# A change to a kernel

A Trainium2 kernel in raw Bass. Each change is traced through the code before it is run; then its result is given, and at the end why.

## The inputs

The reference program's inputs, by name, type and shape:

~~~text
x: float32 [32, 64, 1024]
itok_B_0_15: int32 [32]
L0_cond_weights: float32 [16, 64, 64]
L0_ffn_w: float32 [1024, 1024]
L0_ffn_b: float32 [1024]
L1_cond_weights: float32 [16, 64, 64]
L1_ffn_q_weight: int32 [1024, 1024]
L1_ffn_q_scale: float32 [16384]
L1_ffn_bias: float32 [1024]
L1_ffn_lora_A: float32 [8, 1024]
L1_ffn_lora_B: float32 [1024, 8]
~~~

## The kernel

This version passes the check below. Parts that the changes do not touch are left out, as marked.

~~~python
from contextlib import ExitStack
import numpy as np
import concourse.bass as bass
from concourse import mybir
F32 = mybir.dt.float32
F32R = mybir.dt.float32r
I32 = mybir.dt.int32
I8 = mybir.dt.int8
ALU = mybir.AluOpType
ACT = mybir.ActivationFunctionType
P = 128
BANK = 512
# ... lines 13 to 25 left out
        for _ in range(200):
# ... lines 27 to 46 left out
def build(nc, x, itok, mix0, w0, b0, mix1, q_weight, q_scale, b1, lora_a, lora_b, out):
    B, C, T = x.shape
# ... lines 49 to 51 left out
    NT = B * C // P
    KB = T // P
    NH = T // BANK
    HB = KB // NH
    ND = KB * NH
# ... lines 57 to 60 left out
    SP = 3
    NM = 4
# ... lines 63 to 69 stand in the diff
    out_v = out.rearrange("(t s) c f -> t (s c) f", s=2)
    w0_v = w0.rearrange("(k p) o -> k p o", p=P)
    q_v = q_weight.rearrange("(h o p) (k i) -> h k p o i", h=NH, p=P, i=P)
    scale_v = q_scale.rearrange("(o p g) -> p o g", p=P, g=G)
    lora_b_v = lora_b.rearrange("(o p) r -> p o r", p=P)
# ... lines 75 to 104 stand in the diff
        def ps(name, shape):
            return ctx.enter_context(nc.psum_tensor(name, shape, F32))
        def sem(name):
            return ctx.enter_context(nc.semaphore(name))
        X = sb("X", [P, XS, T], F32)
        hh = sb("hh", [P, 2, KB, P], F32R)
        hl = sb("hl", [P, 2, KB, P], F32R)
        ys = sb("ys", [P, F, BANK], F32)
        col_scale = sb("col_scale", [P, T], F32)
        bias = sb("bias", [P, T], F32)
        mix = sb("mix", [P, NM, P], F32)
        loraA = sb("loraA", [P, T], F32R)
# ... lines 117 to 124 stand in the diff
        side_n = sb("side_n", [P, BANK], F32)
        b_raw = sb("b_raw", [P, KB, R], F32)
# ... lines 127 to 134 stand in the diff
        with ExitStack() as first_use:
            w_in = sb("w_in", [P, KB, T], F32, first_use)
            h23 = sb("h23", [P, 2, 2, KB, P], F32R, first_use)
            a_in = sb("a_in", [P, T], F32, first_use)
# ... lines 139 to 149 stand in the diff
            return hh[:, g % 2, :, :]
        def low(g):
            if g in (2, 3):
                return h23[:, 1, g - 2, :, :]
            return hl[:, g % 2, :, :]
        def x_of(g):
            if g < F:
                return x_first[:, g, :]
            return X[:, g % XS, :]
        def half(g, n):
            return x_of(g)[:, n * BANK:(n + 1) * BANK]
        def side(o, part):
            places = {A12: (0, 0), A11: (0, 1), S2: (1, 0), S3: (1, 1)}
# ... lines 163 to 170 stand in the diff
        acc = ps("acc", [P, F, BANK])
        spare = ps("spare", [P, 2, BANK])
        wT = acc[:, 3, :].rearrange("p (b c) -> p b c", b=HB)
        wT_flat = acc[:, 3, :]
# ... lines 175 to 181 stand in the diff
            return turned(g, h).rearrange("p b c -> p (b c)")
        def flat(h):
# ... lines 184 to 186 left out
        s_xin = [sem(f"s_xin{k}") for k in range(XS)]
        s_spill = [sem(f"s_spill{t}") for t in range(F)]
        s_left = [sem(f"s_left{k}") for k in range(XS)]
        s_win = [sem(f"s_win{i}") for i in range(NH * KB)]
# ... lines 191 to 200 left out
        s_xT = sem("s_xT")
        s_hh = sem("s_hh")
        s_hl = sem("s_hl")
        s_acc = sem("s_acc")
        s_ys = sem("s_ys")
        s_xb = sem("s_xb")
# ... lines 207 to 211 left out
        s_c21 = sem("s_c21")
# ... lines 213 to 229 left out
        s_line = sem("s_line")
        s_max = sem("s_max")
# ... lines 232 to 251 stand in the diff
            if g < F:
                eng.wait_ge(s_x0[g], 16)
# ... lines 254 to 261 stand in the diff
            return max(a for a in range(NTK) if TAKES[a][1] == tile and TAKES[a][2] is not None
                       and n in (None, TAKES[a][2]))
        block = ctx.enter_context(nc.Block())
        @block.sync
        def _(sp):
            def load_x(g):
                if g < F:
                    sp.dma_start(x_of(g), x_v[g]).then_inc(s_x0[g], 16)
                    return
                if g // XS > 1:
                    sp.wait_ge(s_left[g % XS], left_count(g - XS))
                src = out_v[g - NT] if g >= NT else x_v[g]
                sp.dma_start(x_of(g), src).then_inc(s_xin[g % XS], 16)
            def load_mix(g):
                need(sp, s_xT, NH * (g - NM + 1))
                table = mix1 if g >= NT else mix0
                for s in range(2):
                    c = sp.value_load(tok[0:1, 2 * (g % NT) + s:2 * (g % NT) + s + 1],
                                      min_val=0, max_val=NCOND - 1)
                    sp.dma_start(mix[s * C:(s + 1) * C, g % NM, s * C:(s + 1) * C],
                                 table[bass.ds(c, 1)].rearrange("a c d -> c (a d)")
                                 ).then_inc(s_mix[g % NM], 16)
            def load_q(d):
                k, n = PIECES[d]
                need(sp, s_qmid, d - 1)
                sp.dma_start(q_raw[:, d % 2, :, :], q_v[n, k]).then_inc(s_qin[d % 2], 16)
# ... lines 288 to 299 stand in the diff
            sp.dma_start(tok[:, :], itok.rearrange("(a b) -> a b", a=1)).then_inc(s_tok, 16)
            load_x(0)
            sp.wait_ge(s_tok, 16)
            sp.wait_ge(s_fill, 1)
            load_mix(0)
            load_x(1)
            load_mix(1)
            load_x(2)
            load_mix(2)
            load_x(3)
            load_mix(3)
            for k in range(KB):
                sp.dma_start(w_raw(k, 1), w0_v[k][:, BANK:T]).then_inc(s_win[KB + k], 16)
            sp.dma_start(bias[:, :], b0.rearrange("(a f) -> a f", a=1).to_broadcast([P, T])
                         ).then_inc(s_b0, 16)
            sp.wait_ge(s_fill, 4)
            for r in range(4):
                sp.dma_start(a_raw[32 * r:32 * r + R, :], lora_a).then_inc(s_ain, 16)
            load_q(0)
            load_q(1)
            sp.dma_start(scales[:, :, :], scale_v).then_inc(s_scales, 16)
# ... lines 321 to 328 left out
            for g in range(F, NT):
# ... lines 330 to 333 left out
                if g == F:
                    for t in range(F):
                        spill(t)
                else:
                    spill(g - 1)
                    load_x(g + 3)
# ... lines 340 to 357 stand in the diff
                store_half(NP - 1, tile, n)
            for t in range(F):
                sp.wait_ge(s_spill[t], 16)
            for k in range(XS):
                g = max(g for g in range(F, LAST + 1) if g % XS == k)
                sp.wait_ge(s_left[k], left_count(g))
        @block.gpsimd
        def _(pool):
            def add_bias(g):
                arrived(pool, g)
                pool.wait_ge(s_b1 if g >= NT else s_b0, 16)
                pool.wait_ge(s_xT, NH * (g + 1))
                pool.tensor_tensor(x_of(g), x_of(g), bias[:, :], ALU.add).then_inc(s_xb, 1)
            def result_half(q):
                t, n = q % F, q // F
                pool.wait_ge(s_xb, t + 1)
                pool.wait_ge(s_ys, q + 1)
                pool.tensor_tensor(half(t, n), half(t, n), ys[:, t, :], ALU.add).then_inc(s_res0, 1)
            def result(g):
                pool.wait_ge(s_xb, g + 1)
                pool.wait_ge(s_ys, NH * (g + 1))
                at = NH * g % F
                pool.tensor_tensor(x_of(g), x_of(g),
                                   ys[:, at:at + NH, :].rearrange("p a f -> p (a f)"), ALU.add
                                   ).then_inc(s_res0, NH)
            def sums(n, start, stop):
                cols = slice(n * BANK, (n + 1) * BANK)
                for j in range(start, stop):
                    pool.wait_ge(s_abs, n * KB + j + 1)
                    if j == 1:
                        pool.tensor_tensor(col_scale[:, cols], w_raw(ABS[0], n), w_raw(ABS[1], n),
                                           ALU.add).then_inc(s_sum, 1)
                    else:
                        pool.wait_ge(s_sum, n * (KB - 1) + j - 1)
                        pool.tensor_tensor(col_scale[:, cols], col_scale[:, cols],
                                           w_raw(ABS[j], n), ALU.add).then_inc(s_sum, 1)
            def weight(d):
# ... lines 395 to 397 left out
                pool.tensor_tensor(lev, lev, side_n[:, :], ALU.subtract).then_inc(s_lev, 1)
                pool.wait_ge(s_lev, d + 1)
                sc = scales[:, n * HB:(n + 1) * HB, 2 * k:2 * k + 2].unsqueeze(3).to_broadcast(
                    [P, HB, 2, P // 2])
                lev4 = lev.rearrange("p (o g i) -> p o g i", o=HB, g=2)
                pool.tensor_tensor(lev4, lev4, sc, ALU.mult).then_inc(s_wn, 1)
            def weights_of(m):
# ... lines 405 to 421 stand in the diff
                pool.tensor_tensor(side(o, 1).rearrange("p b c -> p (b c)"), plain(i),
                                   side(o, 0).rearrange("p b c -> p (b c)").bitcast(F32), ALU.subtract
# ... lines 424 to 432 stand in the diff
            pool.affine_select(out=ident[:, :], in_=ident[:, :], compare_op=ALU.not_equal, fill=1.0,
                               base=0, pattern=[[-1, P]], channel_multiplier=1).then_inc(s_ident, 1)
            sums(0, 1, KB)
            add_bias(0)
            sums(1, 1, 4)
            add_bias(1)
            sums(1, 4, KB)
# ... lines 440 to 444 left out
            pool.tensor_tensor(loraA[64:P, :], a_raw[64:P, :], loraA[64:P, :].bitcast(F32),
                               ALU.subtract).then_inc(s_al, 1)
# ... lines 447 to 452 left out
            add_bias(3)
# ... lines 454 to 458 left out
            weights_of(5)
            add_bias(F)
# ... lines 461 to 490 stand in the diff
        def _(act):
            def high_x(g, h):
                act.wait_ge(s_xT, NH * g + h + 1)
                if g >= F and h == 0:
                    act.wait_ge(s_acc, F + g - 3 if g < F + 2 else NH * (g - 1))
                act.activation(high(g)[:, h * HB:(h + 1) * HB, :], turned(g, h), ACT.Copy
                               ).then_inc(s_hh, 1)
            def signs(n, k):
# ... lines 499 to 502 left out
                act.wait_ge(s_sign, n * len(SIGNED) + SIGNED.index(k) + 1)
            def absolute(n, k):
                if k in BOTH:
                    act.wait_ge(s_T0, n * KB + k + 1)
# ... lines 507 to 511 left out
            def lines(start, stop):
                for u in range(start, stop):
                    d, number = divmod(u, 2 * NL + 1)
                    parity = d % 2
                    number -= 1
                    if number < 0:
                        act.wait_ge(s_qin[parity], 16 * (d // 2 + 1))
                        need(act, s_line, 2 * NL * (d - 1))
                        act.activation(q_mid[:, parity, :],
                                       q_raw[:, parity, :, :].rearrange("p o i -> p (o i)"), ACT.Copy,
                                       bias=-float(NF4_ZERO)).then_inc(s_qmid, 1)
                        continue
                    sign, j = divmod(number, NL)
                    slope, offset = (above, below)[sign][j]
                    if number == 0:
                        act.wait_ge(s_qmid, d + 1)
                    if j == 0 and sign == 0:
                        need(act, s_wT, d - SP + 1)
                        dst = side_p[:, d % SP, :]
                    elif j == 0:
                        need(act, s_lev, d)
                        dst = side_n[:, :]
                    else:
                        c = NC * sign + j - 1
                        need(act, s_max, 2 * NC * d + c - LR + 1)
                        if d == 0:
                            act.wait_ge(s_T0, NH * KB)
# ... lines 539 to 589 stand in the diff
                               ).then_inc(s_sideh, 1)
            def copy_product(p):
                act.wait_ge(s_prod, NPR * p + 2)
                if p == 0:
                    act.wait_ge(s_res0, NH * NT)
# ... lines 595 to 603 stand in the diff
                high_A(p, A22, 1)
            act.dma_start(b_raw[:, :, :], lora_b_v).then_inc(s_bin, 16)
            for k in range(KB):
                act.dma_start(w_raw(k, 0), w0_v[k][:, 0:BANK]).then_inc(s_win[k], 16)
# ... lines 608 to 641 left out
            absolute(1, 6)
# ... lines 643 to 649 stand in the diff
                    for h in range(NH):
                        act.wait_ge(s_bT, h + 1)
                        act.activation(loraB[:, h * BANK:(h + 1) * BANK], flat(h), ACT.Copy
                                       ).then_inc(s_loraB, 1)
# ... lines 654 to 671 stand in the diff
                dve.wait_ge(s_hh, NH * g + h + 1)
                blocks = slice(h * HB, (h + 1) * HB)
                dve.tensor_tensor(low(g)[:, blocks, :], turned(g, h),
                                  high(g)[:, blocks, :].bitcast(F32), ALU.subtract
                                  ).then_inc(s_hl, 1)
            def ternary(n, k):
                i = n * KB + k
                if k in SIGNED:
                    dve.wait_ge(s_abs, n * KB + ABS.index(k) + 1)
                else:
                    dve.wait_ge(s_win[i], 16)
                    need(dve, s_T0, i - 1)
                    dve.tensor_scalar(spare[:, i % 2, :], w_raw(k, n), -THRESHOLD, None, ALU.is_le
                                      ).then_inc(s_neg, 1)
                    dve.wait_ge(s_neg, n * len(BOTH) + BOTH.index(k) + 1)
                dve.scalar_tensor_tensor(T0[:, n, k, :], w_raw(k, n), THRESHOLD, spare[:, i % 2, :],
                                         ALU.is_ge, ALU.mult if k in SIGNED else ALU.subtract
                                         ).then_inc(s_T0, 1)
# ... lines 690 to 695 stand in the diff
                                  col_scale[:, n * BANK:(n + 1) * BANK], ALU.mult).then_inc(s_ys, 1)
            def maxima(start, stop):
                for v in range(start, stop):
                    d, c = divmod(v, 2 * NC)
                    sign, j = divmod(c, NC)
                    dst = side_n[:, :] if sign else side_p[:, d % SP, :]
                    dve.wait_ge(s_line, 2 * NL * d + NL * sign + j + 2)
                    if j == 0:
                        ins = dve.scalar_tensor_tensor(dst, dst, 0.0, spare[:, c % LR, :],
                                                       ALU.max, ALU.max)
                    else:
# ... lines 707 to 747 stand in the diff
                    dve.wait_ge(s_c21, p + 1)
                    dve.wait_ge(s_xT, NH * (g + 2))
                    ins = dve.tensor_tensor(plain(1), turned_flat(g + 1, 1), plain(0), ALU.add)
                if i == 2:
                    dve.wait_ge(s_S, 4 * p + 1)
                    ins = dve.tensor_tensor(plain(2), plain(1), turned_flat(g, 0), ALU.subtract)
                if i == 3:
                    ins = dve.tensor_tensor(plain(3), turned_flat(g, 0), plain(0), ALU.subtract)
# ... lines 756 to 759 left out
            def take(p, a):
                i, tile, n = TAKES[a]
                dve.wait_ge(s_prod, NPR * p + i + 1)
                bank = acc[:, PRODUCTS[i][2], :]
                if i == 1:
                    dve.wait_ge(s_p1, p + 1)
                if n is None:
# ... lines 767 to 771 left out
                        dve.wait_ge(s_take, taken(p, 2))
# ... lines 773 to 786 stand in the diff
                dve.memset(where, value).then_inc(s_fill, 1)
# ... lines 788 to 795 left out
            for c in (32, 96):
                dve.tensor_tensor(b_wide[:, :, c:c + R], b_raw[:, :, :], b_wide[:, :, 0:R],
                                  ALU.subtract).then_inc(s_b4, 1)
# ... lines 799 to 816 left out
            leave_y(0)
            leave_y(1)
            for k in range(4, KB):
# ... lines 820 to 847 stand in the diff
                    take(p, a)
                    if p + 1 < NP and a == 5:
                        low_A(p + 1, A12, 1)
                        low_A(p + 1, A11, 0)
                    if p + 1 < NP and a == 6:
                        for i in range(1, 5):
                            sum_S(p + 1, i)
                if p + 1 < NP:
                    low_A(p + 1, A22, 1)
        @block.tensor
        def _(pe):
            def mixed(g):
                pe.wait_ge(s_mix[g % NM], 32 * (g // NM + 1))
                arrived(pe, g)
                if g == 2 or g == 3:
# ... lines 863 to 874 stand in the diff
                    mm = pe.matmul(turned(g, k // HB)[:, k % HB, :], x_of(g)[:, k * P:(k + 1) * P],
                                   mix[:, g % NM, :], start=True, stop=True)
                    if k % HB == HB - 1:
                        mm.then_inc(s_xT, 1)
            def first(g, n, h):
# ... lines 880 to 885 left out
                for k in range(h * HB, (h + 1) * HB):
                    pe.wait_ge(s_T0, n * KB + k + 1)
                    for j, a in enumerate((high(g), low(g))):
                        mm = pe.matmul(acc[:, bank_of(q), :], a[:, k, :], T0[:, n, k, :],
                                       start=(k == 0 and j == 0), stop=(k == KB - 1 and j == 1))
                if h == 1:
                    mm.then_inc(s_acc, 1)
            def main(g, n):
                q = NH * g + n
                bank_free(pe, q)
# ... lines 896 to 904 stand in the diff
                    pe.wait_ge(s_Al, 3 * p + {A12: 1, A11: 2, A22: 3}[o])
# ... lines 906 to 917 stand in the diff
                before = [k for k in had if k < i]
                if before:
# ... lines 920 to 930 stand in the diff
                left_ready(p, o)
                if p == 0:
                    right_ready(c)
                terms = [(side(o, 0), 0), (side(o, 1), 0), (side(o, 0), 1)]
                for k in range(HB):
                    for j, (a, part) in enumerate(terms):
                        mm = pe.matmul(acc[:, bank, :], a[:, k, :], w1(part, c, k),
                                       start=(k == 0 and j == 0),
                                       stop=(k == HB - 1 and j == len(terms) - 1))
                mm.then_inc(s_prod, 1)
            def column_sums(n):
                pe.wait_ge(s_sum, (n + 1) * (KB - 1))
# ... lines 943 to 946 left out
            def turn_b():
# ... lines 948 to 950 left out
                for o in range(KB):
                    mm = pe.transpose(xT[:, o // HB, o % HB, :], b_wide[:, o, :], ident[:, :])
                    if o % HB == HB - 1:
                        mm.then_inc(s_bT, 1)
            def turn_w(d):
# ... lines 956 to 963 stand in the diff
                pe.matmul(wT_flat, loraA[:, k * P:(k + 1) * P], loraB[:, n * BANK:(n + 1) * BANK],
                          start=False, stop=True).then_inc(s_wT, 1)
            mixed(0)
            mixed(1)
            first(0, 0, 0)
            mixed(2)
            first(1, 0, 0)
            mixed(3)
# ... lines 972 to 986 left out
            mixed(F)
# ... lines 988 to 1007 stand in the diff
    from concourse import mybir as _mybir
# ... lines 1009 to 1023 left out
~~~

## The check

Each version is built for the chip and then run in the instruction-level simulator with its race detector on. The run must end, and the outputs must be finite and agree with the reference within bounds. A version can fail by a data race, a semaphore race, a deadlock, NaN or inf, wrong values, a read of memory that it has not written, or a refusal by the build. The simulator fills memory that was never written with NaN and refuses most reads of bytes that still belong to an earlier tile.

## Change 1, to the kernel above

~~~diff
--- before.py
+++ after.py
@@ -63,7 +63,8 @@
     LAST = 2 * NT - 1
     F = 4
     XS = 4
-    NP = NT // 2
+    SB = NT + 4
+    NP = (2 * NT - SB) // 2
     assert C * 2 == P and NH == 2 and ND == NT and G == 16 and R == 8
     above, below = nf4_lines()
     x_v = x.rearrange("(t s) c f -> t (s c) f", s=2)
@@ -75,30 +76,36 @@
     BOTH = (2, 4, 6)
     SIGNED = tuple(k for k in range(KB) if k not in BOTH)
     ABS = (0, 1, 3, 2, 5, 4, 7, 6)
-    B11, B21, B22, T1, T2, T3, T4 = range(7)
+    B11, B21, B22, B12, T1, T2, T3, T4 = range(8)
     PIECES = [(j + HB * (r // 2), (0, 1, 1, 0)[r]) for j in range(HB) for r in range(4)]
-    ACT_READS, DVE_READS = (2, 1, 1, 1), (1, 1, 3, 2)
+    BLOCK = (B11, B12, B22, B21)
     A12, A11, S1, S2, S3, S4, A22 = range(7)
-    PRODUCTS = ((A12, B21, 0), (A11, B11, 3), (S1, T1, 1), (S2, T2, 2), (S3, T3, 0), (S4, B22, 3),
+    PRODUCTS = ((A12, B21, 3), (A11, B11, 0), (S1, T1, 1), (S2, T2, 2), (S3, T3, 3), (S4, B22, 0),
                 (A22, T4, 1))
     NPR = len(PRODUCTS)
     U, V = range(2)
     TAKES = ((0, 0, 0), (1, 0, 0), (3, U, None), (2, V, None), (4, 1, 0), (4, 1, 1), (5, 0, 1), (6, 1, 0))
     NTK = len(TAKES)
     SUMS = ((U, 1, 0), (V, 1, 1), (V, 0, 1))
-    W_ORDER = (T4, T2, B11, B21, B22, T1, T3)
-    def reads(counts, d):
-        return d // 4 * sum(counts) + sum(counts[:d % 4])
+    W_ORDER = (T1, T2, B11, B21, B22, T3, B12)
+    NTS = 12
+    COMPLETE = ((T1, 3), (T3, 5), (T2, 6), (T4, 10))
     def share(total, m):
         m = min(m, NH * NT - 3)
         whole = 3 * NH * F + 10 * (NH * (NT - F) - 3)
         return total * (3 * min(m, NH * F) + 10 * max(0, m - NH * F)) // whole
+    def sums_by(m):
+        return NTS * HB * (m - NH * NT) // (NH * (SB - NT))
     def ready_in(d):
         return next(m for m in range(NH * NT) if share(2 * NC * ND, m + 1) >= 2 * NC * (d + 1))
     def turned_in(d):
         return max(NH * F, ready_in(d) + 1)
     def bank_of(q):
+        if q >= NH * NT:
+            return (q + 3) % F
         return q % F if q < 2 * F else (q - 2 * F) % 3
+    def had_bank(q):
+        return max((p for p in range(q) if bank_of(p) == bank_of(q)), default=-1)
     with ExitStack() as ctx:
         def sb(name, shape, dt, until=ctx):
             return until.enter_context(nc.sbuf_tensor(name, shape, dt))
@@ -117,8 +124,7 @@
         loraB = sb("loraB", [P, T], F32R)
         scales = sb("scales", [P, KB, G], F32)
         ident = sb("ident", [P, P], F32)
-        sums_a = sb("sums_a", [P, BANK], F32)
-        sums_b = sb("sums_b", [P, BANK], F32)
+        ones = sb("ones", [P, P], F32)
         q_raw = sb("q_raw", [P, 2, HB, P], I32)
         q_mid = sb("q_mid", [P, 2, BANK], I8)
         side_p = sb("side_p", [P, SP, BANK], F32)
@@ -127,8 +133,9 @@
         tok = sb("tok", [1, B], I32)
         with ExitStack() as first_use:
             T0 = sb("T0", [P, NH, KB, BANK], F32R, first_use)
-        plain_sums = sb("plain_sums", [P, 5, BANK], F32)
-        sides = sb("sides", [P, NH * KB - 5, BANK], F32R)
+        W_T4 = sb("W_T4", [P, 2, HB, BANK], F32R)
+        side_S1 = sb("side_S1", [P, 2, BANK], F32R)
+        plain_sums = sb("plain_sums", [P, NH * KB - 2 * HB - 2, BANK], F32)
         with ExitStack() as first_use:
             x_first = sb("x_first", [P, F, T], F32, first_use)
         W01 = sb("W01", [P, NPR, 2, HB // 2, BANK], F32R)
@@ -139,11 +146,12 @@
             b_wide = sb("b_wide", [P, KB, P], F32, first_use)
         W23 = sb("W23", [P, NPR, 2, HB // 2, BANK], F32R)
         def w1(part, c, j):
+            if c == T4:
+                return W_T4[:, part, j, :]
             return (W01, W23)[j // 2][:, W_ORDER.index(c), part, j % 2, :]
         def w_raw(k, n):
             return w_in[:, k, n * BANK:(n + 1) * BANK]
         a_raw = a_in[:, :]
-        ones = sums_a[:, 0:P]
         def high(g):
             if g in (2, 3):
                 return h23[:, 0, g - 2, :, :]
@@ -163,8 +171,11 @@
             if o in places:
                 buf, h = places[o]
                 return (hh, hl)[part][:, buf, h * HB:(h + 1) * HB, :]
-            at = {S1: 1, S4: 3, A22: 5}[o]
-            return sides[:, at + part, :].rearrange("p (b c) -> p b c", b=HB)
+            if o == S1:
+                at = side_S1[:, part, :]
+            else:
+                at = w1(part, B12, {S4: 0, A22: 2}[o])
+            return at.rearrange("p (b c) -> p b c", b=HB)
         def plain(i):
             return plain_sums[:, i, :]
         xT = ps("xT", [P, NH, HB, P])
@@ -175,7 +186,7 @@
         def turned(g, h):
             if g in (1, 3):
                 return acc[:, 2 + h, :].rearrange("p (b c) -> p b c", b=HB)
-            if g >= NT and g % 2:
+            if g >= SB and g % 2:
                 return spare[:, h, :].rearrange("p (b c) -> p b c", b=HB)
             return xT[:, h, :, :]
         def turned_flat(g, h):
@@ -232,20 +243,24 @@
         s_lev = sem("s_lev")
         s_wn = sem("s_wn")
         s_wT = sem("s_wT")
-        s_wact = sem("s_wact")
-        s_wdve = sem("s_wdve")
+        s_Wh = sem("s_Wh")
+        s_Wl = sem("s_Wl")
+        s_res1 = sem("s_res1")
+        s_T = sem("s_T")
         s_Th = sem("s_Th")
-        s_Tl14 = sem("s_Tl14")
-        s_Tl32 = sem("s_Tl32")
         def need(eng, s, v):
             if v > 0:
                 eng.wait_ge(s, v)
         def bank_free(eng, q):
-            left = q - F if q < 3 * F - 1 else q - 3
-            if left >= 0:
+            left = had_bank(q)
+            if left >= NH * NT:
+                eng.wait_ge(s_res1, left - NH * NT + 1)
+            elif left >= 0:
                 eng.wait_ge(s_ys, left + 1)
         def tile_done(eng, t):
             eng.wait_ge(s_res0, F + t + 1 if t < F else NH * (t + 1))
+        def t_plain(c):
+            return plain({T1: 1, T3: 3, T2: 4, T4: 5}[c])
         def sum_of(i):
             return ys[:, i, :]
         def arrived(eng, g):
@@ -254,8 +269,7 @@
             else:
                 eng.wait_ge(s_xin[g % XS], 16 * (g // XS))
         def left_count(g):
-            stores = g // XS
-            return 16 * (stores + (1 if g >= NT + 2 * (NP - 1) else 0))
+            return 16 * (g // XS + (1 if g >= SB + 2 * (NP - 1) else 0))
         def taken(p, a):
             return NTK * p + a + 1
         def last_of(tile, n=None):
@@ -288,12 +302,15 @@
             def spill(t):
                 tile_done(sp, t)
                 sp.dma_start(out_v[t], x_of(t)).then_inc(s_spill[t] if t < F else s_left[t % XS], 16)
+            def store_one(g):
+                sp.wait_ge(s_res1, NH * (g - NT + 1))
+                sp.dma_start(out_v[g - NT], x_of(g)).then_inc(s_left[g % XS], 16)
             def store(p, tile):
-                g = NT + 2 * p + tile
+                g = SB + 2 * p + tile
                 sp.wait_ge(s_take, taken(p, last_of(tile)))
                 sp.dma_start(out_v[g - NT], x_of(g)).then_inc(s_left[g % XS], 16)
             def store_half(p, tile, n):
-                g = NT + 2 * p + tile
+                g = SB + 2 * p + tile
                 sp.wait_ge(s_take, taken(p, last_of(tile, n)))
                 sp.dma_start(out_v[g - NT][:, n * BANK:(n + 1) * BANK], half(g, n)
                              ).then_inc(s_left[g % XS], 16)
@@ -340,18 +357,26 @@
             sp.wait_ge(s_xb, NT)
             sp.dma_start(bias[:, :], b1.rearrange("(a f) -> a f", a=1).to_broadcast([P, T])
                          ).then_inc(s_b1, 16)
-            load_mix(NT + 3)
-            spill(NT - 1)
-            load_x(NT + 3)
+            for g in range(NT, SB):
+                load_mix(g + 3)
+                if g == NT:
+                    spill(NT - 1)
+                else:
+                    store_one(g - 1)
+                load_x(g + 3)
+            load_mix(SB + 3)
             for p in range(NP):
-                if p + 2 < NP:
-                    load_mix(NT + 2 * p + 4)
-                    load_mix(NT + 2 * p + 5)
-                if p > 0:
+                if p == 0:
+                    store_one(SB - 1)
+                    load_x(SB + 3)
+                else:
+                    if p + 1 < NP:
+                        load_mix(SB + 2 * p + 2)
+                        load_mix(SB + 2 * p + 3)
                     store(p - 1, 1)
                     if p + 1 < NP:
-                        load_x(NT + 2 * p + 2)
-                        load_x(NT + 2 * p + 3)
+                        load_x(SB + 2 * p + 2)
+                        load_x(SB + 2 * p + 3)
                 if p + 1 < NP:
                     store(p, 0)
             for tile, n in ((0, 0), (1, 1), (0, 1), (1, 0)):
@@ -405,17 +430,6 @@
                 for d in range(ND):
                     if ready_in(d) == m:
                         weight(d)
-            def low_sums_of(m):
-                for d in range(ND):
-                    if turned_in(d) == m - 1 and d % 4 in (1, 3):
-                        j, last = d // 4, d % 4 == 3
-                        pool.wait_ge(s_Th, 4 * j + (4 if last else 1))
-                        if d == 3:
-                            pool.wait_ge(s_spill[0], 16)
-                            pool.wait_ge(s_spill[1], 16)
-                        c = T4 if last else T1
-                        pool.tensor_tensor(w1(1, c, j), sums_a[:, :], w1(0, c, j).bitcast(F32),
-                                           ALU.subtract).then_inc(s_Tl14, 1)
             def low_side(p, i):
                 o = (S1, S2, S3, S4)[i - 1]
                 pool.wait_ge(s_sideh, NPR * p + o + 1)
@@ -424,9 +438,9 @@
                                    ).then_inc(s_Sl, 1)
             def add_sum(p, i):
                 which, tile, n = SUMS[i]
-                pool.wait_ge(s_xb, NT + 2 * p + tile + 1)
+                pool.wait_ge(s_xb, SB + 2 * p + tile + 1)
                 pool.wait_ge(s_take, taken(p, 2 + which))
-                t = half(NT + 2 * p + tile, n)
+                t = half(SB + 2 * p + tile, n)
                 pool.tensor_tensor(t, t, sum_of(which), ALU.add).then_inc(s_sum2, 1)
             pool.memset(ident[:, :], 0.0).then_inc(s_zero, 1)
             pool.wait_ge(s_zero, 1)
@@ -461,30 +475,27 @@
             weights_of(6)
             result_half(F + 2)
             weights_of(7)
-            for g in range(F, NT):
+            for g in range(F, SB):
                 if g == F:
                     result_half(F + 3)
-                else:
+                elif g <= NT:
                     result(g - 1)
                 weights_of(NH * g)
-                low_sums_of(NH * g)
                 add_bias(g + 1)
                 weights_of(NH * g + 1)
-                low_sums_of(NH * g + 1)
             low_side(0, 1)
-            result(NT - 1)
             low_side(0, 2)
-            add_bias(NT + 1)
+            add_bias(SB + 1)
             low_side(0, 3)
             low_side(0, 4)
             for p in range(NP):
                 for i in range(len(SUMS)):
                     add_sum(p, i)
                 if p + 1 < NP:
-                    add_bias(NT + 2 * p + 2)
+                    add_bias(SB + 2 * p + 2)
                     low_side(p + 1, 1)
                     low_side(p + 1, 2)
-                    add_bias(NT + 2 * p + 3)
+                    add_bias(SB + 2 * p + 3)
                     low_side(p + 1, 3)
                     low_side(p + 1, 4)
         @block.scalar
@@ -539,51 +550,41 @@
                         dst = spare[:, c % LR, :]
                     act.activation(dst, q_mid[:, parity, :], ACT.Copy, scale=slope, bias=offset
                                    ).then_inc(s_line, 1)
-            def piece(d):
-                j, r = divmod(d, 4)
+            def high_w(d):
                 act.wait_ge(s_wT, d + 1)
                 if d == 0:
                     act.wait_ge(s_acc, NH * F)
-                if r != 1:
-                    act.activation(w1(0, (B11, None, B22, B21)[r], j), wT_flat, ACT.Copy
-                                   ).then_inc(s_wact, 1)
-                if r == 0:
-                    need(act, s_Tl14, 2 * j)
-                    act.activation(sums_a[:, :], wT_flat, ACT.Copy).then_inc(s_wact, 1)
-                if r == 1:
-                    need(act, s_Tl32, 2 * j)
-                    act.activation(sums_b[:, :], wT_flat, ACT.Copy).then_inc(s_wact, 1)
-            def high_sums(d):
-                j, r = divmod(d, 4)
-                todo = {1: ((2, T1, sums_a),), 2: ((4, T3, sums_b), (5, T2, sums_a)),
-                        3: ((7, T4, sums_a),)}
-                for i, c, src in todo.get(r, ()):
-                    act.wait_ge(s_wdve, sum(DVE_READS) * j + i)
-                    if j == 0 and c == T2:
-                        act.wait_ge(s_spill[2], 16)
-                    if j == 0 and c == T4:
-                        act.wait_ge(s_spill[0], 16)
-                    act.activation(w1(0, c, j), src[:, :], ACT.Copy).then_inc(s_Th, 1)
+                act.activation(w1(0, BLOCK[d % 4], d // 4), wT_flat, ACT.Copy).then_inc(s_Wh, 1)
+            def high_sums(start, stop):
+                for u in range(start, stop):
+                    j, step = divmod(u, NTS)
+                    for c, at in COMPLETE:
+                        if step + 1 == at:
+                            act.wait_ge(s_T, u + 1)
+                            if u + 1 == COMPLETE[0][1]:
+                                for t in range(F):
+                                    act.wait_ge(s_spill[t], 16)
+                            act.activation(w1(0, c, j), t_plain(c), ACT.Copy).then_inc(s_Th, 1)
             def high_A(p, o, h):
-                g = NT + 2 * p + (o == A22)
+                g = SB + 2 * p + (o == A22)
                 act.wait_ge(s_xT, NH * g + h + 1)
                 if p == 0:
-                    act.wait_ge(s_acc, NH * NT if o == A22 else NH * (NT - 1))
+                    act.wait_ge(s_acc, NH * SB if o == A22 else NH * (SB - 1))
                 else:
                     act.wait_ge(s_prod, NPR * (p - 1) + o + 1)
                 act.activation(side(o, 0), turned(g, h), ACT.Copy).then_inc(s_sideh, 1)
             def copy_A21(p):
-                act.wait_ge(s_xT, NH * (NT + 2 * p + 1) + 1)
+                act.wait_ge(s_xT, NH * (SB + 2 * p + 1) + 1)
                 if p == 0:
-                    act.wait_ge(s_acc, NH * NT - 1)
+                    act.wait_ge(s_T, NTS * HB)
                 else:
                     act.wait_ge(s_S, 4 * p)
-                act.activation(plain(0), turned_flat(NT + 2 * p + 1, 0), ACT.Copy).then_inc(s_c21, 1)
+                act.activation(plain(0), turned_flat(SB + 2 * p + 1, 0), ACT.Copy).then_inc(s_c21, 1)
             def high_S(p, i):
                 o = (S1, S2, S3, S4)[i - 1]
                 act.wait_ge(s_S, 4 * p + i)
                 if p == 0:
-                    act.wait_ge(s_acc, NH * NT - 1 if o == S1 else NH * NT)
+                    act.wait_ge(s_acc, NH * SB)
                 else:
                     act.wait_ge(s_prod, NPR * (p - 1) + o + 1)
                 act.activation(side(o, 0).rearrange("p b c -> p (b c)"), plain(i), ACT.Copy
@@ -595,9 +596,10 @@
                 else:
                     act.wait_ge(s_take, taken(p - 1, 2))
                 act.activation(sum_of(2), acc[:, PRODUCTS[1][2], :], ACT.Copy).then_inc(s_p1, 1)
-            def left_sides(p):
+            def left_A(p):
                 high_A(p, A12, 1)
                 high_A(p, A11, 0)
+            def left_S(p):
                 copy_A21(p)
                 for i in range(1, 5):
                     high_S(p, i)
@@ -643,7 +645,7 @@
             act.wait_ge(s_ain, 64)
             act.activation(loraA[:, :], a_raw, ACT.Copy).then_inc(s_ah, 1)
             per = (2 * NL + 1) * ND
-            for g in range(NT):
+            for g in range(SB):
                 if g == 1:
                     colscale(1)
                 if g == 2:
@@ -654,18 +656,21 @@
                 for m in (NH * g, NH * g + 1):
                     for d in range(ND):
                         if turned_in(d) == m - 1:
-                            piece(d)
-                    if F - 1 <= g < NT - 1:
+                            high_w(d)
+                    if F - 1 <= g < SB - 1:
                         high_x(g + 1, m % NH)
-                    lines(share(per, m), share(per, m + 1))
-                    for d in range(ND):
-                        if turned_in(d) == m - 1:
-                            high_sums(d)
-            left_sides(0)
+                    elif m == NH * SB - 2:
+                        left_A(0)
+                    if g < NT:
+                        lines(share(per, m), share(per, m + 1))
+                    else:
+                        high_sums(sums_by(m), sums_by(m + 1))
+            left_S(0)
             for p in range(NP):
                 copy_product(p)
                 if p + 1 < NP:
-                    left_sides(p + 1)
+                    left_A(p + 1)
+                    left_S(p + 1)
         @block.vector
         def _(dve):
             def low_x(g, h):
@@ -690,6 +695,12 @@
             def leave_y(q):
                 n = q // F if q < 2 * F else q % NH
                 dve.wait_ge(s_acc, q + 1)
+                if q >= NH * NT:
+                    g = q // NH
+                    dve.wait_ge(s_xb, g + 1)
+                    dve.tensor_tensor(half(g, n), half(g, n), acc[:, bank_of(q), :], ALU.add
+                                      ).then_inc(s_res1, 1)
+                    return
                 dve.wait_ge(s_colscale, n + 1)
                 need(dve, s_res0, q - F + 1)
                 dve.tensor_tensor(ys[:, q % F, :], acc[:, bank_of(q), :],
@@ -707,41 +718,56 @@
                         dve.wait_ge(s_max, v)
                         ins = dve.tensor_tensor(dst, dst, spare[:, c % LR, :], ALU.max)
                     ins.then_inc(s_max, 1)
-            def piece(d):
-                j, r = divmod(d, 4)
-                dve.wait_ge(s_wact, reads(ACT_READS, d + 1))
-                if r != 1:
-                    c = (B11, None, B22, B21)[r]
-                    dve.tensor_tensor(w1(1, c, j), wT_flat, w1(0, c, j).bitcast(F32),
-                                      ALU.subtract).then_inc(s_wdve, 1)
-                if r == 1:
-                    dve.tensor_tensor(sums_a[:, :], wT_flat, sums_a[:, :], ALU.subtract
-                                      ).then_inc(s_wdve, 1)
-                if r == 2:
-                    dve.tensor_tensor(sums_b[:, :], wT_flat, sums_b[:, :], ALU.subtract
-                                      ).then_inc(s_wdve, 1)
-                    dve.wait_ge(s_Tl14, 2 * j + 1)
-                    dve.tensor_tensor(sums_a[:, :], wT_flat, sums_a[:, :], ALU.subtract
-                                      ).then_inc(s_wdve, 1)
-                if r == 3:
-                    dve.wait_ge(s_Tl32, 2 * j + 2)
-                    dve.tensor_tensor(sums_a[:, :], wT_flat, sums_a[:, :], ALU.subtract
-                                      ).then_inc(s_wdve, 1)
-            def low_sums(d):
-                j = d // 4
-                for i, c, src in ((2, T3, sums_b), (3, T2, sums_a)):
-                    dve.wait_ge(s_Th, 4 * j + i)
-                    if j == 0 and c == T2:
-                        dve.wait_ge(s_spill[3], 16)
-                    dve.tensor_tensor(w1(1, c, j), src[:, :], w1(0, c, j).bitcast(F32),
-                                      ALU.subtract).then_inc(s_Tl32, 1)
+            def low_w(d):
+                at = (BLOCK[d % 4], d // 4)
+                dve.wait_ge(s_Wh, d + 1)
+                dve.tensor_tensor(w1(1, *at), wT_flat, w1(0, *at).bitcast(F32), ALU.subtract
+                                  ).then_inc(s_Wl, 1)
+            def sums_of_blocks(start, stop):
+                for u in range(start, stop):
+                    j, step = divmod(u, NTS)
+                    def block(c, part):
+                        return w1(part, c, j).bitcast(F32)
+                    def combine(out, a, b, op, after):
+                        dve.wait_ge(s_T, NTS * j + after) if j or after else None
+                        dve.tensor_tensor(out, a, b, op).then_inc(s_T, 1)
+                    def low_part(c):
+                        dve.wait_ge(s_Th, 4 * j + 1 + [i for i, _ in COMPLETE].index(c))
+                        dve.tensor_tensor(w1(1, c, j), t_plain(c), block(c, 0), ALU.subtract
+                                          ).then_inc(s_T, 1)
+                    if step == 0:
+                        dve.wait_ge(s_Wl, 4 * (j + 1))
+                        dve.wait_ge(s_acc, NH * NT)
+                        combine(plain(0), block(B12, 0), block(B12, 1), ALU.add, 0)
+                    elif step == 1:
+                        combine(plain(1), plain(0), block(B11, 0), ALU.subtract, 1)
+                    elif step == 2:
+                        combine(plain(1), plain(1), block(B11, 1), ALU.subtract, 2)
+                    elif step == 3:
+                        combine(plain(2), block(B22, 0), block(B22, 1), ALU.add, 0)
+                    elif step == 4:
+                        combine(plain(3), plain(2), plain(0), ALU.subtract, 4)
+                    elif step == 5:
+                        combine(plain(4), plain(2), plain(1), ALU.subtract, 4)
+                    elif step == 6:
+                        low_part(T1)
+                    elif step == 7:
+                        combine(plain(5), block(B21, 0), plain(4), ALU.subtract, 6)
+                    elif step == 8:
+                        low_part(T3)
+                    elif step == 9:
+                        combine(plain(5), plain(5), block(B21, 1), ALU.add, 8)
+                    elif step == 10:
+                        low_part(T2)
+                    else:
+                        low_part(T4)
             def low_A(p, o, h):
-                g = NT + 2 * p + (o == A22)
+                g = SB + 2 * p + (o == A22)
                 dve.wait_ge(s_sideh, NPR * p + o + 1)
                 dve.tensor_tensor(side(o, 1), turned(g, h), side(o, 0).bitcast(F32), ALU.subtract
                                   ).then_inc(s_Al, 1)
             def sum_S(p, i):
-                g = NT + 2 * p
+                g = SB + 2 * p
                 if p > 0:
                     dve.wait_ge(s_Sl, 4 * (p - 1) + i)
                 if i == 1:
@@ -773,14 +799,14 @@
                     dve.tensor_tensor(sum_of(tile), bank, sum_of(2 if tile == U else U), ALU.add
                                       ).then_inc(s_take, 1)
                     return
-                dve.wait_ge(s_xb, NT + 2 * p + tile + 1)
+                dve.wait_ge(s_xb, SB + 2 * p + tile + 1)
                 earlier = [b for b in range(a) if TAKES[b][1:] == (tile, n)]
                 if earlier:
                     dve.wait_ge(s_take, taken(p, earlier[-1]))
                 summed = [b for b in range(len(SUMS)) if SUMS[b][1:] == (tile, n)]
                 if summed:
                     dve.wait_ge(s_sum2, len(SUMS) * p + summed[0] + 1)
-                t = half(NT + 2 * p + tile, n)
+                t = half(SB + 2 * p + tile, n)
                 dve.tensor_tensor(t, t, bank, ALU.add).then_inc(s_take, 1)
             for where, value in ((mix[:, :, :], 0.0), (b_wide[:, :, :], 0.0), (ones[:, :], 1.0),
                                  (a_raw, 0.0)):
@@ -820,28 +846,28 @@
                 ternary(1, k)
             leave_y(2)
             per = 2 * NC * ND
-            for g in range(NT):
+            for g in range(SB):
                 for m in (NH * g, NH * g + 1):
                     if g >= F:
                         leave_y(m - 1)
                     for d in range(ND):
                         if turned_in(d) == m - 1:
-                            piece(d)
-                    if F - 1 <= g < NT - 1:
+                            low_w(d)
+                    if F - 1 <= g < SB - 1:
                         low_x(g + 1, m % NH)
-                    elif m == NH * NT - 2:
+                    elif m == NH * SB - 2:
                         low_A(0, A12, 1)
                         low_A(0, A11, 0)
-                    elif m == NH * NT - 1:
+                    if g < NT:
+                        maxima(share(per, m), share(per, m + 1))
+                    else:
+                        sums_of_blocks(sums_by(m), sums_by(m + 1))
+                    if m == NH * SB - 1:
                         for i in range(1, 5):
                             sum_S(0, i)
-                    maxima(share(per, m), share(per, m + 1))
-                    for d in range(ND):
-                        if turned_in(d) == m - 1 and d % 4 == 2:
-                            low_sums(d)
                     if g < F and m % NH == 0:
                         leave_y(F - 1 + g)
-            leave_y(NH * NT - 1)
+            leave_y(NH * SB - 1)
             low_A(0, A22, 1)
             for p in range(NP):
                 for a in range(NTK):
@@ -863,12 +889,12 @@
                     pe.wait_ge(s_hl, NH * (g - 1))
                 elif g == F:
                     pe.wait_ge(s_loraB, NH)
-                elif F < g <= NT:
+                elif F < g <= SB:
                     pe.wait_ge(s_hl, NH * g)
-                elif g == NT + 1:
+                elif g == SB + 1:
                     pe.wait_ge(s_max, 2 * NC * ND)
-                elif g > NT + 1:
-                    p = (g - NT) // 2 - 1
+                elif g > SB + 1:
+                    p = (g - SB) // 2 - 1
                     pe.wait_ge(s_S, 4 * (p + 1))
                     pe.wait_ge(s_Al, 3 * p + (3 if g % 2 else 2))
                 for k in range(KB):
@@ -896,9 +922,18 @@
                 if n == 0:
                     pe.wait_ge(s_hl, NH * (g + 1))
                 for k in range(KB):
-                    for j, a in enumerate((high(g), low(g))):
-                        mm = pe.matmul(acc[:, bank_of(q), :], a[:, k, :], T0[:, n, k, :],
-                                       start=(k == 0 and j == 0), stop=(k == KB - 1 and j == 1))
+                    if g < NT:
+                        terms = [(high(g), T0[:, n, k, :]), (low(g), T0[:, n, k, :])]
+                    else:
+                        if g == NT:
+                            pe.wait_ge(s_Wl, PIECES.index((k, n)) + 1)
+                        c = ((B11, B12), (B21, B22))[k // HB][n]
+                        wh, wl = w1(0, c, k % HB), w1(1, c, k % HB)
+                        terms = [(high(g), wh), (low(g), wh), (high(g), wl)]
+                    for j, (a, b) in enumerate(terms):
+                        mm = pe.matmul(acc[:, bank_of(q), :], a[:, k, :], b,
+                                       start=(k == 0 and j == 0),
+                                       stop=(k == KB - 1 and j == len(terms) - 1))
                 mm.then_inc(s_acc, 1)
             def left_ready(p, o):
                 if o in (A12, A11, A22):
@@ -906,12 +941,8 @@
                 else:
                     pe.wait_ge(s_Sl, 4 * p + {S1: 1, S2: 2, S3: 3, S4: 4}[o])
             def right_ready(c):
-                if c in (B11, B21, B22):
-                    pe.wait_ge(s_wdve, reads(DVE_READS, ND))
-                elif c in (T1, T4):
-                    pe.wait_ge(s_Tl14, 2 * HB - (c == T1))
-                else:
-                    pe.wait_ge(s_Tl32, 2 * HB - (c == T3))
+                if c in (T1, T2, T3, T4):
+                    pe.wait_ge(s_T, NTS * (HB - 1) + {T1: 7, T3: 9, T2: 11, T4: 12}[c])
             def bank_left(p, i):
                 bank = PRODUCTS[i][2]
                 had = [k for k in range(NPR) if PRODUCTS[k][2] == bank]
@@ -920,11 +951,9 @@
                     pe.wait_ge(s_take, taken(p, max(a for a in range(NTK) if TAKES[a][0] == before[-1])))
                 elif p > 0:
                     pe.wait_ge(s_take, taken(p - 1, max(a for a in range(NTK) if TAKES[a][0] == had[-1])))
-                elif bank == F - 1:
-                    pe.wait_ge(s_wact, reads(ACT_READS, ND))
-                    pe.wait_ge(s_wdve, reads(DVE_READS, ND))
                 else:
-                    pe.wait_ge(s_ys, NH * NT - 2 + bank)
+                    q = max(q for q in range(NH * SB) if bank_of(q) == bank)
+                    pe.wait_ge(s_res1, q - NH * NT + 1)
             def product(p, i):
                 o, c, bank = PRODUCTS[i]
                 bank_left(p, i)
@@ -956,8 +985,7 @@
                 k, n = PIECES[d]
                 pe.wait_ge(s_wn, d + 1)
                 pe.wait_ge(s_ys, NH * F)
-                need(pe, s_wact, reads(ACT_READS, d))
-                need(pe, s_wdve, reads(DVE_READS, d))
+                need(pe, s_Wl, d)
                 for j in range(HB):
                     pe.matmul(wT[:, j, :], side_p[:, d % SP, j * P:(j + 1) * P], ident[:, :],
                               is_transpose=True, start=(j == 0), stop=False)
@@ -988,20 +1016,20 @@
             first(3, 1, 0)
             first(3, 1, 1)
             pe.wait_ge(s_al, 1)
-            for g in range(F, NT):
+            for g in range(F, SB):
                 mixed(g + 1)
                 for n in range(NH):
                     main(g, n)
                     for d in range(ND):
                         if turned_in(d) == NH * g + n:
                             turn_w(d)
-                    if g == NT - 1 and n == 0:
-                        mixed(NT + 1)
+                    if g == SB - 1 and n == 0:
+                        mixed(SB + 1)
             for p in range(NP):
                 for i in range(NPR):
                     product(p, i)
                     if p + 1 < NP and i in (4, 5):
-                        mixed(NT + 2 * p + i - 2)
+                        mixed(SB + 2 * p + i - 2)
 def kernel(**inputs):
     import numpy as _np
     import concourse.bacc as _bacc
~~~

### Trace

1. Diff in order.
 - Constants: SB=NT+4, and NP is recomputed. B12 is added, products swap banks 0 and 3, W_ORDER changes, `bank_of` and `had_bank` change.
 - SBUF: `sums_a`, `sums_b` and `sides` go. `ones`, `W_T4` and `side_S1` come, and `plain_sums` has 6 slots.
 - `side`, `turned` and the semaphores (s_Wh, s_Wl, s_res1, s_T) change.
 - SP adds `store_one` and a g=NT..SB-1 loop. Pool drops `low_sums_of`.
 - ACT gets `high_w` and `high_sums`. DVE gets `low_w`, `sums_of_blocks` and a new `leave_y` arm.
 - PE `main` gets a three-term form; `right_ready`, `bank_left` and `turn_w` change.

2. Numbers. P=128, C=64, NH=2 gives T=1024, KB=8, HB=4, ND=16=NT. SB=20, LAST=31, NP=6. Tiles 16..19 go through `main` (q=32..39) and tiles 20..31 form six pairs.

3. Space. T0 is 2·8·2 KiB=32 KiB. Its successors are W_T4 16 KiB, side_S1 4 KiB and plain_sums 6·2=12 KiB, again 32. Two 2 KiB tiles leave and `ones` adds 512 B, so the total shrinks.

4. Overlays. x_first (16 KiB) lies under the first two 8 KiB entries of W01, now T1 and T2. ACT writes T1 first, at u=2, where `if u + 1 == COMPLETE[0][1]` waits all four s_spill. T2 follows on ACT, and the low parts follow s_Th. W23 covers w_in (T1, T2, B11, B21), h23 (B22, T3), then a_in and b_wide (B12). B12 with j=2 is d=9, long after `act.wait_ge(s_acc, NH * F)`; PE has passed s_al and `turn_b`. T0's bytes are first overwritten by plain(0), behind `dve.wait_ge(s_acc, NH * NT)`, the last T0 matmul.

5. Are the weight pieces ready for q=32? `share` saturates at 29, so ready_in(15)=28, turned_in(15)=29, and low_w(15) runs on DVE at m=30. PIECES by r are (top,0), (top,1), (bottom,1), (bottom,0), which match BLOCK=(B11,B12,B22,B21). `main` picks ((B11,B12),(B21,B22))[k//HB][n] and waits on the matching s_Wl. Every (k,n) is waited for at g=16, so the later B products need no wait.

6. Banks. q=32..35 use 3,0,1,2 and q=36..39 the same. had_bank(33)=29 → s_ys≥30, 34→31, 35→32, 36→left 32 → s_res1≥1. For q=8, had is 4; for q=11 it is 8; both as before. For q=32, had is 7, so s_ys≥8, yet bank 3 also held wT. Can PE's first matmul into bank 3 overtake low_w(15)'s read? Its own wait is only s_Wl≥1 (k=0, n=0). However `mixed(17)` and `main(16,0)` wait s_hl≥34, raised by low_x(16,1) on DVE at m=31. DVE issues low_w(15) at m=30 before low_x(16,0) and low_x(16,1). The Trainium skill gives VectorE's queue as strict FIFO, and held that the pipe drains between ops, though not as a visibility fence for a same-engine read after write. Here the hazard is a read before another engine's write, behind two later completed DVE ops. ACT's read is before low_w(15) through s_Wh. The order holds by in-order completion on DVE, without a direct wait; it is the thinnest link.

7. Sums. Each of 12 steps raises s_T once, 48 in all.
 - Step 1 waits 1, step 2 waits 2, step 4 waits 4, step 5 waits 4 (plain(2) at count 4, plain(1) at 3), step 7 waits 6, step 9 waits 8.
 - T1=B12−B11 is at count 3, T3=B22−B12 at 5, T2=B22−T1 at 6, T4=B21−T2 at 10; COMPLETE agrees.
 - low_part indices give s_Th 4j+1, +2, +3, +4 in the ACT order T1, T3, T2, T4.
 - For the next j, ACT's read of plain(1) is behind low_part(T1), and plain(5)'s behind step 11.
 - Step 0 waits s_Wl≥4(j+1), at most 16.
 - `right_ready` uses 36+{7,9,11,12}, exactly the low parts.

8. Deadlock in these trips? sums_by gives 6 steps per m. At m=32 ACT makes T1, T3, T2 from u 2, 4, 5, and DVE asks for them at m=33. ACT at m=33 serves T4 at u=9, and DVE wants it at u=11. At m=38 ACT runs left_A(0), needing s_xT≥42 (mixed(20), waiting s_hl≥40 from m=37) and s_acc≥38, which frees hh[0]. No circle. At m=39 DVE's sum_S(0,1) waits s_c21; ACT needs s_T≥48, already issued before it, and s_xT≥43 from mixed(21).

9. mixed(21) writes `spare` after s_max is full; `turned` sends tiles 17 and 19 to xT. It needs x(21): SP issues load_x(21) after store_one(17), s_res1≥4, from leave_y(35) at m=36. PE has by then issued main(17,1). main(19,1) needs s_res1≥4 too. high_S waits s_acc≥40, which does not need S; leave_y(39) follows sum_S on DVE, and sum_S does not wait on high_S for p=0.

10. Reused operand space. S4 sits in B12 j=0, A22 in B12 j=2. PE's last B12 read is before s_acc≥40, waited by both. DVE's reads in step 0 are before s_T≥48 and s_S. side_S1 waits s_acc≥40 also. Types are F32R written by ACT, Pool and DVE, legal for the matmul.

11. Pool. result(15) runs at g=16 with s_ys≥32 (leave_y(31), DVE m=32). add_bias(17)..(20) follow, then (21). leave_y(32) waits s_xb≥17, given by add_bias(16) at g=15. `copy_product(0)` waits s_res0≥32, so ys is free.

12. SP counts. load_x(20) waits s_left[0]≥64: spills 4, 8, 12 and store 16. load_x(23) waits 64: 7, 11, 15, 19. load_x(24) waits 80: tile 20 is stored in p=0. At the end, slot 2 has 6,10,14,18,22,26 plus two halves of 30 = 8, and left_count(30)=16·(7+1). Slot 0: 4..28 is seven, 28//4=7. load_mix(23) needs s_xT≥40, load_mix(25) s_xT≥44; both come without SP's later work. Mix tables 20..23 are loaded before p=0's products use mixed(22) and mixed(23).

13. Product banks. First use at p=0: bank 3→q 36→s_res1≥5, bank 0→6, 1→7, 2→8. Product 4 on bank 3 waits take 0; product 5 on bank 0 waits take 1, which waits s_p1, closing ACT's copy. U, V and the takes are untouched.

14. Values. Dropping low×low keeps the three-term precision the products already had. `leave_y` adds acc to x with bias without `col_scale`, as the second layer's takes do.

15. Weighing: every count closes. The riskiest access is q=32's write to bank 3 after wT, closed by `pe.wait_ge(s_hl, NH * (g + 1))` with DVE's in-order completion. If that order were not credited, the result would be a data race; the likelier forecast is a pass.

Verdict before the run: it passes the check (chance of passing: 80 in 100).

### Result

The version passed the check. It also gave the right result on a Trainium2 chip.

## Why change 1 passed

A near version deadlocked:

~~~text
DeadlockException: Deadlock detected!
simulate(): machine quiescent with 37 timeline(s) still parked — deadlock:
  core 0 I-1419: parked on SemWait { wait: SyncWait { sync_type: semaphore, id: 160, ant_name: Some("s_sideh"), wait_mode: sem_ge_imm, wait_value: Some(3), wait_reg: None }, receive_overhead_ns: 35 }
  core 0 I-2121: parked on SemWait { wait: SyncWait { sync_type: semaphore, id: 184, ant_name: Some("s_T"), wait_mode: sem_ge_imm, wait_value: Some(39), wait_reg: None }, receive_overhead_ns: 8 }
[cut]
~~~

From that version to this one:

~~~diff
--- before.py
+++ after.py
@@ -597,7 +597,8 @@
                     act.wait_ge(s_take, taken(p - 1, 2))
                 act.activation(sum_of(2), acc[:, PRODUCTS[1][2], :], ACT.Copy).then_inc(s_p1, 1)
-            def left_sides(p):
+            def left_A(p):
                 high_A(p, A12, 1)
                 high_A(p, A11, 0)
+            def left_S(p):
                 copy_A21(p)
                 for i in range(1, 5):
@@ -659,13 +660,16 @@
                     if F - 1 <= g < SB - 1:
                         high_x(g + 1, m % NH)
+                    elif m == NH * SB - 2:
+                        left_A(0)
                     if g < NT:
                         lines(share(per, m), share(per, m + 1))
                     else:
                         high_sums(sums_by(m), sums_by(m + 1))
-            left_sides(0)
+            left_S(0)
             for p in range(NP):
                 copy_product(p)
                 if p + 1 < NP:
-                    left_sides(p + 1)
+                    left_A(p + 1)
+                    left_S(p + 1)
         @block.vector
         def _(dve):
~~~

The place most easily broken is m = 38 (`NH * SB - 2`). There DVE issues `low_A(0, A12, 1)` and `low_A(0, A11, 0)`, waiting for `s_sideh` 1 and 2, before `sums_of_blocks(36, 42)`. ACT keeps step by `elif m == NH * SB - 2: left_A(0)`, ahead of `high_sums(36, 42)`. `left_A(0)` needs only `s_xT` 42 and 41 and `s_acc` 38, none of which depends on the block sums still to come.

In the near version both copies stood in `left_sides(0)`, after the whole ACT loop. ACT then met `high_sums` at u = 38 (j = 3, step 2) and waited `s_T` ≥ 39. That is the message's second line; no other printed wait gives 39. DVE had raised `s_T` to 36 and likely stood at `s_sideh` ≥ 1, whose increment came later on ACT. The printed `s_sideh` ≥ 3 is Pool's `low_side(0, 1)`, a victim further down. The message lines shown do not name the DVE wait.

The deciding rule comes from the code: ACT and DVE each issue in order, so an increment the other awaits must stand before a wait that needs what the other issues only behind its own wait for that increment. The skill pages give both queues as strict FIFO. For the passing version, the result above reports a chip run with the right result.

The trace in hindsight. Step 8 decided it: it placed `left_A(0)` at m = 38, traced its waits, 42 and 38, and found no circle. It did not name the other half, DVE's `low_A` before the last sums, so the cycle was closed without being spelled out. Step 4's "PE has passed s_al and `turn_b`" leans partly on left-out lines for the place where `turn_b` is called. Step 6's doubt, bank 3 taken by q = 32 after `wT`, is recounted right: `low_w(15)` stands at m = 30, and `s_hl` ≥ 34 comes from m = 31. The race detector accepted that order, and the chip run was right, though one right run is no proof of the order there.

To carry over. When work for a later phase is moved into one engine's loop ahead of sums exchanged with another engine, check that the engine producing its inputs issues them at the same trip, before its own wait on those sums.
